# DLRM tower: embedding lookups, pairwise feature dots and a three-layer MLP

A Trainium2 kernel in raw Bass, and a series of changes to it. Each change is traced through the code, then its result is given.

Seven small tables are looked up by one-hot matmuls into `acc`, the other tables by indirect DMAs whose rows the tensor engine transposes through `turn`; ScalarE copies both into `feat_t`. For each tile of 128 batch rows, `gram_unit` writes dot products into `dots[0]` and `dots[1]` in turn, and `copy_first` on ScalarE and `fold` on VectorE gather the wanted pairs into `gram`. VectorE transposes and packs them, the tensor engine turns them through `bank(...)`, and three layers follow in `acc`, `acc2` and `acc3`. Each `dots` tensor spans two PSUM banks: `bank(i)` is the first, and `acc2[i]` lies in the second, where `acc3` is partition 0 of `acc2[0]`. Every engine runs its own block, and counted semaphores alone order the engines against each other.

## The inputs

The reference program's inputs, by name, type and shape:

~~~text
r_bottom_output: float32 [512, 128]
ids: int32 [512, 26]
tbl_0: float32 [1000, 128]
tbl_1: float32 [1250, 128]
tbl_2: float32 [12500, 128]
tbl_3: float32 [125000, 128]
tbl_4: float32 [1250, 128]
tbl_5: float32 [1000, 128]
tbl_6: float32 [1250, 128]
tbl_7: float32 [1000, 128]
tbl_8: float32 [1250, 128]
tbl_9: float32 [12500, 128]
tbl_10: float32 [1250, 128]
tbl_11: float32 [1250, 128]
tbl_12: float32 [1250, 128]
tbl_13: float32 [1000, 128]
tbl_14: float32 [12500, 128]
tbl_15: float32 [1000, 128]
tbl_16: float32 [12500, 128]
tbl_17: float32 [1250, 128]
tbl_18: float32 [12500, 128]
tbl_19: float32 [1000, 128]
tbl_20: float32 [1000, 128]
tbl_21: float32 [1000, 128]
tbl_22: float32 [1000, 128]
tbl_23: float32 [12500, 128]
tbl_24: float32 [1250, 128]
tbl_25: float32 [1250, 128]
W_top1: float32 [479, 512]
b_top1: float32 [512]
W_top2: float32 [512, 256]
b_top2: float32 [256]
W_top3: float32 [256, 1]
~~~

## The kernel

This version passes the check below.

~~~python
import concourse.bass as bass
from concourse import mybir
from contextlib import ExitStack
LOOKED_UP = 7
CHUNKS = 8
def split_tables(rows):
    fit = [i for i, n in enumerate(rows) if n == min(rows) and n % CHUNKS == 0 and n // CHUNKS <= 128]
    looked_up = fit[:LOOKED_UP]
    return [i for i in range(len(rows)) if i not in looked_up], looked_up
def dlrm_tower_kernel(nc, r_dram, ids_dram, tables, w1_pairs_dram, w1_bottom_dram, b1_dram, w2_dram, b2_dram,
                      w3_dram, y_dram):
    fp32, fp32r, fp16, i32 = mybir.dt.float32, mybir.dt.float32r, mybir.dt.float16, mybir.dt.int32
    ALU = mybir.AluOpType
    ACT = mybir.ActivationFunctionType
    BATCH, NTAB = ids_dram.shape
    D = r_dram.shape[1]
    NF = NTAB + 1
    GATHERED, LOOKUPS = split_tables([t.shape[0] for t in tables])
    NX = len(LOOKUPS)
    NGF = 1 + len(GATHERED)
    ROWS = tables[LOOKUPS[0]].shape[0]
    RP = ROWS // CHUNKS
    FP = 32
    TB = 128
    TILES = BATCH // TB
    SG = TB // FP
    NQ = TB // SG
    HALF = NF // 2
    KC = HALF + 1
    CH = 3
    KR = KC * NF // CH
    H1 = w1_bottom_dram.shape[1]
    H2 = w2_dram.shape[1]
    O1, O2 = H1 // 128, H2 // 128
    OB = O1 // 2
    GRP = 4
    GROUPS = [list(range(a, min(a + GRP, NGF))) for a in range(0, NGF, GRP)]
    NG = len(GROUPS)
    ALL = [(t, g) for t in range(TILES) for g in range(NG)]
    LAG = 1
    EARLY = NX - LAG
    UQ = 8
    UNITS = NQ // UQ
    BANK = 512
    ctx = ExitStack()
    with ctx:
        def sb(name, shape, dt=fp32):
            return ctx.enter_context(nc.sbuf_tensor(name, shape, dt))
        def sem(name):
            return ctx.enter_context(nc.semaphore(name))
        ids_all = sb("ids_all", [TB, TILES, NTAB], i32)
        ids_half = sb("ids_half", [TB, TILES, NX], fp16)
        raw = sb("raw", [TB, TILES, NGF, D])
        feat_t = sb("feat_t", [D, TILES, NQ, SG, FP])
        gram = sb("gram", [128, NQ, KC])
        pairs = sb("pairs", [TB, KC, FP])
        packed = sb("packed", [TB, KC, NF])
        pairs_t = sb("pairs_t", [KR, CH, TB])
        w1_pairs = sb("w1_pairs", [KR, CH, H1])
        w1_bottom = sb("w1_bottom", [D, H1])
        w2 = sb("w2", [128, O1, H2])
        w3 = sb("w3", [128, O2])
        b1 = sb("b1", [128, O1])
        b2 = sb("b2", [128, O2])
        h1 = sb("h1", [128, O1, TB])
        h2 = sb("h2", [128, O2, TB])
        y_row = sb("y_row", [1, BATCH])
        ident = sb("ident", [128, 128])
        ident_half = sb("ident_half", [128, 128], fp16)
        second = sb("second", [128, UQ, HALF], i32)
        row_int = sb("row_int", [RP, CHUNKS], i32)
        row_no = sb("row_no", [RP, CHUNKS])
        act_warm = sb("act_warm", [128, 1])
        NSTAGE = 3
        table = [sb(f"table{i}", [RP, CHUNKS * D]) for i in range(NSTAGE)]
        high = [sb(f"high{i}", [RP, CHUNKS * D], fp32r) for i in range(2)]
        low = [sb(f"low{i}", [RP, CHUNKS * D], fp32r) for i in range(2)]
        ids_row = [sb(f"ids_row{i}", [RP, BATCH]) for i in range(2)]
        onehot = [sb(f"onehot{i}", [RP, CHUNKS, BATCH], fp32r) for i in range(2)]
        turn = [ctx.enter_context(nc.psum_tensor(f"turn{i}", [128, BANK], fp32)) for i in range(2)]
        dots = [ctx.enter_context(nc.psum_tensor(f"dots{i}", [128, UQ, 128], fp32)) for i in range(2)]
        acc = [ctx.enter_context(nc.psum_tensor(f"acc{i}", [128, BANK], fp32)) for i in range(2)]
        def bank(i):
            return dots[i][:, 0:BANK // 128, :].rearrange("p a b -> p (a b)")
        ids_in = sem("ids_in")
        bottom_in = sem("bottom_in")
        table_in = [sem(f"table_in{i}") for i in range(NSTAGE)]
        tower_in = sem("tower_in")
        group_in = [sem(f"group_in{t}_{g}") for t, g in ALL]
        pool_set = sem("pool_set")
        ident_ready = sem("ident_ready")
        mask_quadrant = sem("mask_quadrant")
        lookup_consts = sem("lookup_consts")
        mask_ready = sem("mask_ready")
        padding_ready = sem("padding_ready")
        high_ready = sem("high_ready")
        low_ready = sem("low_ready")
        ids_spread = sem("ids_spread")
        ids_row_ready = sem("ids_row_ready")
        onehot_ready = sem("onehot_ready")
        looked_up = sem("looked_up")
        lookup_copied = sem("lookup_copied")
        turned = sem("turned")
        group_copied = sem("group_copied")
        unit_done = sem("unit_done")
        first_copied = sem("first_copied")
        folded = sem("folded")
        pairs_ready = sem("pairs_ready")
        packed_ready = sem("packed_ready")
        pairs_turned = sem("pairs_turned")
        pairs_t_act = sem("pairs_t_act")
        pairs_t_dve = sem("pairs_t_dve")
        acc1_done = sem("acc1_done")
        h1_act = sem("h1_act")
        h1_dve = sem("h1_dve")
        acc2_done = sem("acc2_done")
        h2_ready = sem("h2_ready")
        y_done = sem("y_done")
        y_ready = sem("y_ready")
        y_out = sem("y_out")
        TOWER = 6 * 16
        acc2 = [dots[i][:, BANK // 128:, :].rearrange("p a b -> p (a b)")[:, 0:TB] for i in range(2)]
        acc3 = dots[0][0:1, BANK // 128, 0:TB]
        def groups_beside(t):
            return range(max(EARLY, (t + 1) * NG), min((t + 2) * NG, len(ALL)))
        block = ctx.enter_context(nc.Block())
        @block.sync
        def _(sp):
            def load_table(x):
                source = tables[LOOKUPS[x]].rearrange("(p c) d -> p (c d)", c=CHUNKS)
                sp.dma_start(table[x % NSTAGE][:], source).then_inc(table_in[x % NSTAGE], 16)
            sp.dma_start(ids_all[:], ids_dram.rearrange("(t p) f -> p t f", p=TB)).then_inc(ids_in, 16)
            for x in range(NSTAGE):
                load_table(x)
            sp.dma_start(raw[:, :, 0, :], r_dram.rearrange("(t p) d -> p t d", p=TB)).then_inc(bottom_in, 16)
            for x in range(NSTAGE, NX):
                sp.wait_ge(low_ready, x - NSTAGE + 1)
                load_table(x)
            sp.dma_start(w1_pairs[:], w1_pairs_dram.rearrange("(c k) n -> k c n", c=CH)).then_inc(tower_in, 16)
            sp.dma_start(w1_bottom[:], w1_bottom_dram).then_inc(tower_in, 16)
            sp.dma_start(w2[:], w2_dram.rearrange("(c p) n -> p c n", p=128)).then_inc(tower_in, 16)
            with nc.allow_non_contiguous_dma(reason="one column of a few hundred values, once"):
                sp.dma_start(w3[:], w3_dram.rearrange("(c p) one -> p (c one)", p=128)).then_inc(tower_in, 16)
                sp.dma_start(b1[:], b1_dram.rearrange("(c p) -> p c", p=128)).then_inc(tower_in, 16)
                sp.dma_start(b2[:], b2_dram.rearrange("(c p) -> p c", p=128)).then_inc(tower_in, 16)
            sp.wait_ge(y_ready, TILES)
            sp.dma_start(y_dram, y_row[:]).then_inc(y_out, 16)
            sp.wait_ge(y_out, 16)
        @block.gpsimd
        def _(pool):
            nc.gpsimd.memset(ident[:], 1.0)
            nc.gpsimd.memset(second[0:FP], 1).then_inc(pool_set, 1)
            pool.wait_ge(pool_set, 1)
            nc.gpsimd.affine_select(out=ident[:], in_=ident[:], compare_op=ALU.is_equal, fill=0.0, base=0,
                                    pattern=[[-1, 128]], channel_multiplier=1).then_inc(ident_ready, 1)
            nc.gpsimd.iota(row_int[:], pattern=[[1, CHUNKS]], base=0, channel_multiplier=CHUNKS).then_inc(ident_ready, 1)
            nc.gpsimd.affine_select(out=second[0:FP], in_=second[0:FP], compare_op=ALU.is_gt, fill=0.0, base=0,
                                    pattern=[[0, UQ], [-1, HALF]], channel_multiplier=1).then_inc(pool_set, 1)
            pool.wait_ge(pool_set, 2)
            nc.gpsimd.affine_select(out=second[0:FP], in_=second[0:FP], compare_op=ALU.is_ge, fill=0.0, base=HALF,
                                    pattern=[[0, UQ], [1, HALF]], channel_multiplier=-1).then_inc(mask_quadrant, 1)
            pool.wait_ge(ids_in, 16)
            for k, (t, g) in enumerate(ALL):
                for f in GROUPS[g]:
                    if f > 0:
                        i = GATHERED[f - 1]
                        nc.gpsimd.indirect_dma_start(
                            out=raw[:, t, f, :], out_offset=None, in_=tables[i],
                            in_offset=bass.IndirectOffsetOnAxis(ap=ids_all[:, t, i:i + 1], axis=0),
                        ).then_inc(group_in[k], 16)
        @block.scalar
        def _(act):
            nc.scalar.activation(act_warm[:], nc.const_aps.tensor(0.0, (128, 1)), ACT.Relu)
            def take_high(x):
                act.wait_ge(table_in[x % NSTAGE], 16 * (x // NSTAGE + 1))
                if x >= 2:
                    act.wait_ge(looked_up, x - 1)
                nc.scalar.copy(high[x % 2][:], table[x % NSTAGE][:]).then_inc(high_ready, 1)
            def copy_ids_row(x):
                act.wait_ge(ids_spread, x + 1)
                if x >= 2:
                    act.wait_ge(onehot_ready, CHUNKS * (x - 1))
                nc.scalar.copy(ids_row[x % 2][:], bank(x % 2)[0:RP, :]).then_inc(ids_row_ready, 1)
            def copy_lookup(x):
                act.wait_ge(looked_up, x + 1)
                nc.scalar.copy(feat_t[:, :, :, :, NGF + x].rearrange("d t q s -> d t s q"),
                               acc[x % 2][:].rearrange("d (t s q) -> d t s q", t=TILES, s=SG)).then_inc(lookup_copied, 1)
            def copy_group(k):
                t, g = ALL[k]
                fs = GROUPS[g]
                act.wait_ge(turned, k + 1)
                nc.scalar.copy(feat_t[:, t, :, :, fs[0]:fs[-1] + 1].rearrange("d q s f -> d f s q"),
                               turn[k % 2][:, 0:len(fs) * TB].rearrange("d (f s q) -> d f s q", s=SG, q=NQ),
                               ).then_inc(group_copied, 1)
            def copy_first(t, u):
                act.wait_ge(unit_done, t * UNITS + u + 1)
                for s in range(SG):
                    own = slice(s * FP, (s + 1) * FP)
                    nc.scalar.copy(gram[own, u * UQ:(u + 1) * UQ, :],
                                   dots[u % 2][own, :, s * NF:s * NF + KC]).then_inc(first_copied, 1)
            def relu1(t):
                act.wait_ge(acc1_done, 2 * t + 1)
                for o in range(OB):
                    last = nc.scalar.activation(h1[:, o, :], acc[0][:, o * TB:(o + 1) * TB], ACT.Relu,
                                                bias=b1[:, o:o + 1])
                last.then_inc(h1_act, 1)
            def relu2(t):
                for o in range(O2):
                    act.wait_ge(acc2_done, t * O2 + o + 1)
                    nc.scalar.activation(h2[:, o, :], acc2[o], ACT.Relu, bias=b2[:, o:o + 1]).then_inc(h2_ready, 1)
            for x in range(2):
                take_high(x)
                copy_ids_row(x)
            for x in range(NX):
                copy_lookup(x)
                if x + 2 < NX:
                    take_high(x + 2)
                    copy_ids_row(x + 2)
                if x >= LAG:
                    copy_group(x - LAG)
            for k in range(EARLY, NG):
                copy_group(k)
            act.wait_ge(tower_in, TOWER)
            for t in range(TILES):
                for u in range(UNITS):
                    copy_first(t, u)
                if t > 0:
                    relu2(t - 1)
                act.wait_ge(pairs_turned, 2 * t + 1)
                nc.scalar.copy(pairs_t[:, 0, :], bank(0)[0:KR, 0:TB]).then_inc(pairs_t_act, 1)
                between = groups_beside(t)
                for k in between[:3]:
                    copy_group(k)
                relu1(t)
                for k in between[3:]:
                    copy_group(k)
            relu2(TILES - 1)
        @block.vector
        def _(dve):
            def clear_padding(t):
                nc.vector.memset(feat_t[:, t, :, :, NF:FP], 0.0).then_inc(padding_ready, 1)
            clear_padding(0)
            clear_padding(1)
            dve.wait_ge(ids_in, 16)
            dve.wait_ge(ident_ready, 2)
            for x, i in enumerate(LOOKUPS):
                nc.vector.tensor_copy(ids_half[:, :, x:x + 1], ids_all[:, :, i:i + 1])
            nc.vector.tensor_copy(row_no[:], row_int[:])
            nc.vector.tensor_copy(ident_half[:], ident[:]).then_inc(lookup_consts, 1)
            for x in range(NX):
                dve.wait_ge(high_ready, x + 1)
                nc.vector.tensor_tensor(low[x % 2][:], table[x % NSTAGE][:], high[x % 2][:].bitcast(fp32),
                                        ALU.subtract).then_inc(low_ready, 1)
                dve.wait_ge(ids_row_ready, x + 1)
                if x == 0:
                    dve.wait_ge(lookup_consts, 1)
                if x >= 2:
                    dve.wait_ge(looked_up, x - 1)
                for c in range(CHUNKS):
                    nc.vector.tensor_scalar(onehot[x % 2][:, c, :], ids_row[x % 2][:], row_no[:, c:c + 1], None,
                                            ALU.is_equal).then_inc(onehot_ready, 1)
            dve.wait_ge(mask_quadrant, 1)
            for s in range(1, SG):
                nc.vector.tensor_copy(second[s * FP:(s + 1) * FP], second[0:FP]).then_inc(mask_ready, 1)
            dve.wait_ge(mask_ready, SG - 1)
            def fold(t, u):
                for s in range(SG):
                    own = slice(s * FP, (s + 1) * FP)
                    dve.wait_ge(first_copied, (t * UNITS + u) * SG + s + 1)
                    last = nc.vector.copy_predicated(gram[own, u * UQ:(u + 1) * UQ, 0:HALF], second[own],
                                                     dots[u % 2][own, :, s * NF + KC:(s + 1) * NF])
                last.then_inc(folded, 1)
            def copy_y(t):
                dve.wait_ge(y_done, t + 1)
                nc.vector.tensor_copy(y_row[:, t * TB:(t + 1) * TB], acc3).then_inc(y_ready, 1)
            dve.wait_ge(tower_in, TOWER)
            for t in range(TILES):
                for u in range(UNITS):
                    fold(t, u)
                if t + 2 < TILES:
                    clear_padding(t + 2)
                dve.wait_ge(folded, (t + 1) * UNITS)
                nc.vector.transpose(pairs[:], gram[:].rearrange("p q k -> p k q")).then_inc(pairs_ready, 1)
                dve.wait_ge(pairs_ready, t + 1)
                nc.vector.tensor_copy(packed[:], pairs[:, :, 0:NF]).then_inc(packed_ready, 1)
                dve.wait_ge(pairs_turned, 2 * t + 2)
                nc.vector.tensor_copy(pairs_t[:, 1:, :].rearrange("k c b -> k (c b)"),
                                      bank(1)[0:KR, 0:(CH - 1) * TB]).then_inc(pairs_t_dve, 1)
                if t > 0:
                    copy_y(t - 1)
                dve.wait_ge(acc1_done, 2 * t + 2)
                for o in range(OB, O1):
                    at = (o - OB) * TB
                    last = nc.vector.tensor_scalar(h1[:, o, :], acc[1][:, at:at + TB], b1[:, o:o + 1], 0.0,
                                                   ALU.add, ALU.max)
                last.then_inc(h1_dve, 1)
            copy_y(TILES - 1)
        @block.tensor
        def _(pe):
            def spread_ids(x):
                if x >= 2:
                    pe.wait_ge(ids_row_ready, x - 1)
                for t in range(TILES):
                    last = nc.tensor.matmul(bank(x % 2)[0:RP, t * TB:(t + 1) * TB],
                                            ids_half[:, t, x:x + 1].broadcast_to((TB, RP)), ident_half[:],
                                            start=True, stop=True)
                last.then_inc(ids_spread, 1)
            def look_up(x):
                if x >= 2:
                    pe.wait_ge(lookup_copied, x - 1)
                pe.wait_ge(low_ready, x + 1)
                for c in range(CHUNKS):
                    pe.wait_ge(onehot_ready, x * CHUNKS + c + 1)
                    for part in (high, low):
                        last = nc.tensor.matmul(acc[x % 2][:], part[x % 2][:, c * D:(c + 1) * D],
                                                onehot[x % 2][:, c, :], start=(c == 0 and part is high),
                                                stop=(c == CHUNKS - 1 and part is low))
                last.then_inc(looked_up, 1)
            def turn_group(k):
                t, g = ALL[k]
                pe.wait_ge(group_in[k], 16 * (len(GROUPS[g]) - (g == 0)))
                if k == 0:
                    pe.wait_ge(bottom_in, 16)
                if k >= 2:
                    pe.wait_ge(group_copied, k - 1)
                for i, f in enumerate(GROUPS[g]):
                    last = nc.tensor.transpose(turn[k % 2][:, i * TB:(i + 1) * TB], raw[:, t, f, :], ident[:])
                last.then_inc(turned, 1)
            def gram_unit(t, u):
                if t * UNITS + u >= 2:
                    pe.wait_ge(folded, t * UNITS + u - 1)
                for i in range(UQ):
                    q = u * UQ + i
                    last = nc.tensor.matmul(dots[u % 2][:, i, 0:SG * NF],
                                            feat_t[:, t, q].rearrange("d s f -> d (s f)"),
                                            feat_t[:, t, q, :, 0:NF], start=True, stop=True)
                last.then_inc(unit_done, 1)
            def acc1(o):
                return acc[o // OB][:, (o % OB) * TB:(o % OB + 1) * TB]
            def layer1_bottom(t):
                if t > 0:
                    pe.wait_ge(h1_act, t)
                    pe.wait_ge(h1_dve, t)
                for o in range(O1):
                    nc.tensor.matmul(acc1(o), w1_bottom[:, o * 128:(o + 1) * 128],
                                     feat_t[:, t, :, :, 0].rearrange("d q s -> d s q"),
                                     start=(o % OB == 0), stop=False, skip_group_check=True)
            def layer1_pairs(t, o, chunks):
                pe.wait_ge(pairs_t_act, t + 1)
                if chunks[-1] > 0:
                    pe.wait_ge(pairs_t_dve, t + 1)
                for c in chunks:
                    last = nc.tensor.matmul(acc1(o), w1_pairs[:, c, o * 128:(o + 1) * 128], pairs_t[:, c, :],
                                            start=False, stop=(c == CH - 1), skip_group_check=True)
                if chunks[-1] == CH - 1 and o % OB == OB - 1:
                    last.then_inc(acc1_done, 1)
            def layer2(t):
                pe.wait_ge(folded, (t + 1) * UNITS if t == TILES - 1 else (t + 2) * UNITS - 1)
                if t > 0:
                    pe.wait_ge(y_ready, t)
                pe.wait_ge(h1_act, t + 1)
                for half in range(2):
                    if half == 1:
                        pe.wait_ge(h1_dve, t + 1)
                    for o in range(O2):
                        if half == 0 and o == 1 and t < TILES - 1:
                            pe.wait_ge(folded, (t + 2) * UNITS)
                        for c in range(half * OB, (half + 1) * OB):
                            last = nc.tensor.matmul(acc2[o], w2[:, c, o * 128:(o + 1) * 128], h1[:, c, :],
                                                    start=(c == 0), stop=(c == O1 - 1))
                        if half == 1:
                            last.then_inc(acc2_done, 1)
            def layer3(t):
                for c in range(O2):
                    pe.wait_ge(h2_ready, t * O2 + c + 1)
                    last = nc.tensor.matmul(acc3, w3[:, c:c + 1], h2[:, c, :], start=(c == 0), stop=(c == O2 - 1))
                last.then_inc(y_done, 1)
            pe.wait_ge(lookup_consts, 1)
            for x in range(2):
                spread_ids(x)
            for x in range(NX):
                look_up(x)
                if x + 2 < NX:
                    spread_ids(x + 2)
                if x >= LAG:
                    turn_group(x - LAG)
            for k in range(EARLY, NG):
                turn_group(k)
            pe.wait_ge(lookup_copied, NX)
            pe.wait_ge(ids_row_ready, NX)
            pe.wait_ge(tower_in, TOWER)
            for t in range(TILES):
                pe.wait_ge(group_copied, (t + 1) * NG)
                pe.wait_ge(padding_ready, t + 1)
                if t > 1:
                    pe.wait_ge(y_ready, t - 1)
                for u in range(UNITS):
                    gram_unit(t, u)
                layer1_bottom(t)
                if t > 0:
                    layer2(t - 1)
                pe.wait_ge(packed_ready, t + 1)
                pe.wait_ge(folded, (t + 1) * UNITS)
                for c in range(CH):
                    dst = bank(0)[0:KR, 0:TB] if c == 0 else bank(1)[0:KR, (c - 1) * TB:c * TB]
                    last = nc.tensor.transpose(dst, packed[:].rearrange("b k f -> b (k f)")[:, c * KR:(c + 1) * KR],
                                               ident[:])
                    if c != 1:
                        last.then_inc(pairs_turned, 1)
                if t > 0:
                    layer3(t - 1)
                between = groups_beside(t)
                for k in between[:2]:
                    turn_group(k)
                for o in range(O1):
                    layer1_pairs(t, o, [0])
                for o in range(O1):
                    layer1_pairs(t, o, range(1, CH))
                    for k in between[2 + o:3 + o]:
                        turn_group(k)
            layer2(TILES - 1)
            layer3(TILES - 1)
def pair_rows(order):
    features = len(order)
    half = features // 2
    rows, places = [], []
    for k in range(half + 1):
        for f in range(features):
            if k < half and k < f <= k + half:
                other = k + half + 1
            elif 1 <= (k - f) % features <= half:
                other = k
            else:
                continue
            a, b = sorted((order[f], order[other]))
            rows.append(a * features - a * (a + 1) // 2 + b - a - 1)
            places.append(k * features + f)
    return rows, places
def kernel(**inputs):
    import numpy as np
    import concourse.bacc as bacc
    from concourse.bass_utils import run_bass_kernel_spmd
    features = np.asarray(inputs["ids"]).shape[1] + 1
    gathered, looked_up = split_tables([np.asarray(inputs[f"tbl_{i}"]).shape[0] for i in range(features - 1)])
    order = [0] + [i + 1 for i in gathered + looked_up]
    n_pairs = features * (features - 1) // 2
    rows, places = pair_rows(order)
    w1 = np.asarray(inputs["W_top1"])
    w1_pairs = np.zeros(((features // 2 + 1) * features, w1.shape[1]), w1.dtype)
    w1_pairs[places] = w1[rows]
    names = ["r_bottom_output", "ids"] + [f"tbl_{i}" for i in range(features - 1)]
    arrays = {n: np.ascontiguousarray(inputs[n]) for n in names}
    arrays["w1_pairs"] = w1_pairs
    arrays["w1_bottom"] = np.ascontiguousarray(w1[n_pairs:])
    for n in ("b_top1", "W_top2", "b_top2", "W_top3"):
        arrays[n] = np.ascontiguousarray(inputs[n])
    nc = bacc.Bacc("TRN2", target_bir_lowering=False, num_devices=1)
    ap = {n: nc.dram_tensor(f"in_{n}", a.shape, mybir.dt.from_np(a.dtype), kind="ExternalInput").ap()
          for n, a in arrays.items()}
    batch = arrays["ids"].shape[0]
    y = nc.dram_tensor("y", (1, batch), mybir.dt.float32, kind="ExternalOutput").ap()
    dlrm_tower_kernel(nc, ap["r_bottom_output"], ap["ids"], [ap[f"tbl_{i}"] for i in range(features - 1)],
                      ap["w1_pairs"], ap["w1_bottom"], ap["b_top1"], ap["W_top2"], ap["b_top2"], ap["W_top3"], y)
    got = run_bass_kernel_spmd(nc, [{f"in_{n}": a for n, a in arrays.items()}], core_ids=[0])
    return got.results[0]["y"].reshape(batch, 1)
~~~

## The check

Each version is built for the chip and then run in the instruction-level simulator with its race detector on. The run must end, and the outputs must be finite and agree with the reference within bounds. A version can fail by a data race (a PSUM bank conflict among them), a semaphore race, a deadlock, NaN or inf, wrong values, a read of memory that it has not written, or a refusal by the build. The simulator fills memory that was never written with NaN and refuses most reads of bytes that still belong to an earlier tile.

## Change 1, to the kernel above

~~~diff
--- before.py
+++ after.py
@@ -391,7 +391,6 @@
             pe.wait_ge(tower_in, TOWER)
             for t in range(TILES):
                 pe.wait_ge(group_copied, (t + 1) * NG)
-                pe.wait_ge(padding_ready, t + 1)
                 if t > 1:
                     pe.wait_ge(y_ready, t - 1)
                 for u in range(UNITS):
~~~

The change removes the tensor engine's wait on `padding_ready` at the top of each tile, so nothing waits on that semaphore any more. Two things are to be checked: whether other waits order `clear_padding(0)` and `clear_padding(1)` before the `gram_unit` reads of `feat_t`, and whether the later waits on vector-engine semaphores do the same for each `clear_padding(t + 2)`.

`gram_unit` takes all FP columns of `feat_t[:, t, q]` as its stationary operand, padding included. VectorE's first two instructions are the memsets of tiles 0 and 1. Behind them stand the copies into `ids_half`, `row_no` and `ident_half`, the last of which increments `lookup_consts`, and the tensor engine's first line is `pe.wait_ge(lookup_consts, 1)`. The Trainium skill's page "PSUM — Partial Sum Buffer" calls VectorE's queue a strict FIFO, so both memsets are complete by the time that later copy's increment arrives. Both memsets have landed.

The 512 columns of `acc` make TILES 4, so `clear_padding(t + 2)` runs for t = 0 and 1. Behind it VectorE runs `nc.vector.transpose`, waits for it with `dve.wait_ge(pairs_ready, t + 1)`, and runs the copy that increments `packed_ready`. The tensor engine waits `pe.wait_ge(packed_ready, t + 1)` in tile t and reads that padding in tile t + 2. Count 1 covers tile 2, and count 2 covers tile 3.

These columns have no earlier reader, and ScalarE writes only columns below NF. `padding_ready` climbs to 4 with no waiter, which blocks nothing.

Verdict: it passes the check.

Result: the version passed the check.

## Change 2, on top of change 1

~~~diff
--- before.py
+++ after.py
@@ -108,8 +108,7 @@
         pairs_ready = sem("pairs_ready")
         packed_ready = sem("packed_ready")
         pairs_turned = sem("pairs_turned")
-        pairs_t_act = sem("pairs_t_act")
-        pairs_t_dve = sem("pairs_t_dve")
+        pairs_t_ready = sem("pairs_t_ready")
         acc1_done = sem("acc1_done")
         h1_act = sem("h1_act")
         h1_dve = sem("h1_dve")
@@ -226,21 +225,13 @@
                     copy_first(t, u)
                 if t > 0:
                     relu2(t - 1)
-                act.wait_ge(pairs_turned, 2 * t + 1)
-                nc.scalar.copy(pairs_t[:, 0, :], bank(0)[0:KR, 0:TB]).then_inc(pairs_t_act, 1)
-                between = groups_beside(t)
-                for k in between[:3]:
+                for k in groups_beside(t):
                     copy_group(k)
                 relu1(t)
-                for k in between[3:]:
-                    copy_group(k)
             relu2(TILES - 1)
         @block.vector
         def _(dve):
-            def clear_padding(t):
-                nc.vector.memset(feat_t[:, t, :, :, NF:FP], 0.0).then_inc(padding_ready, 1)
-            clear_padding(0)
-            clear_padding(1)
+            nc.vector.memset(feat_t[:, :, :, :, NF:FP], 0.0).then_inc(padding_ready, 1)
             dve.wait_ge(ids_in, 16)
             dve.wait_ge(ident_ready, 2)
             for x, i in enumerate(LOOKUPS):
@@ -277,17 +268,15 @@
             for t in range(TILES):
                 for u in range(UNITS):
                     fold(t, u)
-                if t + 2 < TILES:
-                    clear_padding(t + 2)
                 dve.wait_ge(folded, (t + 1) * UNITS)
                 nc.vector.transpose(pairs[:], gram[:].rearrange("p q k -> p k q")).then_inc(pairs_ready, 1)
                 dve.wait_ge(pairs_ready, t + 1)
                 nc.vector.tensor_copy(packed[:], pairs[:, :, 0:NF]).then_inc(packed_ready, 1)
-                dve.wait_ge(pairs_turned, 2 * t + 2)
-                nc.vector.tensor_copy(pairs_t[:, 1:, :].rearrange("k c b -> k (c b)"),
-                                      bank(1)[0:KR, 0:(CH - 1) * TB]).then_inc(pairs_t_dve, 1)
                 if t > 0:
                     copy_y(t - 1)
+                dve.wait_ge(pairs_turned, t + 1)
+                nc.vector.tensor_copy(pairs_t[:].rearrange("k c b -> k (c b)"),
+                                      bank(0)[0:KR, 0:CH * TB]).then_inc(pairs_t_ready, 1)
                 dve.wait_ge(acc1_done, 2 * t + 2)
                 for o in range(OB, O1):
                     at = (o - OB) * TB
@@ -345,31 +334,26 @@
                     nc.tensor.matmul(acc1(o), w1_bottom[:, o * 128:(o + 1) * 128],
                                      feat_t[:, t, :, :, 0].rearrange("d q s -> d s q"),
                                      start=(o % OB == 0), stop=False, skip_group_check=True)
-            def layer1_pairs(t, o, chunks):
-                pe.wait_ge(pairs_t_act, t + 1)
-                if chunks[-1] > 0:
-                    pe.wait_ge(pairs_t_dve, t + 1)
-                for c in chunks:
-                    last = nc.tensor.matmul(acc1(o), w1_pairs[:, c, o * 128:(o + 1) * 128], pairs_t[:, c, :],
-                                            start=False, stop=(c == CH - 1), skip_group_check=True)
-                if chunks[-1] == CH - 1 and o % OB == OB - 1:
-                    last.then_inc(acc1_done, 1)
+            def layer1_pairs(t):
+                pe.wait_ge(pairs_t_ready, t + 1)
+                for o in range(O1):
+                    for c in range(CH):
+                        last = nc.tensor.matmul(acc1(o), w1_pairs[:, c, o * 128:(o + 1) * 128], pairs_t[:, c, :],
+                                                start=False, stop=(c == CH - 1), skip_group_check=True)
+                    if o % OB == OB - 1:
+                        last.then_inc(acc1_done, 1)
             def layer2(t):
                 pe.wait_ge(folded, (t + 1) * UNITS if t == TILES - 1 else (t + 2) * UNITS - 1)
-                if t > 0:
-                    pe.wait_ge(y_ready, t)
                 pe.wait_ge(h1_act, t + 1)
-                for half in range(2):
-                    if half == 1:
-                        pe.wait_ge(h1_dve, t + 1)
-                    for o in range(O2):
-                        if half == 0 and o == 1 and t < TILES - 1:
-                            pe.wait_ge(folded, (t + 2) * UNITS)
-                        for c in range(half * OB, (half + 1) * OB):
-                            last = nc.tensor.matmul(acc2[o], w2[:, c, o * 128:(o + 1) * 128], h1[:, c, :],
-                                                    start=(c == 0), stop=(c == O1 - 1))
-                        if half == 1:
-                            last.then_inc(acc2_done, 1)
+                for o in range(O2):
+                    if o == 1 and t < TILES - 1:
+                        pe.wait_ge(folded, (t + 2) * UNITS)
+                    for c in range(O1):
+                        if o == 0 and c == OB:
+                            pe.wait_ge(h1_dve, t + 1)
+                        last = nc.tensor.matmul(acc2[o], w2[:, c, o * 128:(o + 1) * 128], h1[:, c, :],
+                                                start=(c == 0), stop=(c == O1 - 1))
+                    last.then_inc(acc2_done, 1)
             def layer3(t):
                 for c in range(O2):
                     pe.wait_ge(h2_ready, t * O2 + c + 1)
@@ -398,25 +382,16 @@
                 layer1_bottom(t)
                 if t > 0:
                     layer2(t - 1)
+                    layer3(t - 1)
+                for k in groups_beside(t):
+                    turn_group(k)
                 pe.wait_ge(packed_ready, t + 1)
-                pe.wait_ge(folded, (t + 1) * UNITS)
                 for c in range(CH):
-                    dst = bank(0)[0:KR, 0:TB] if c == 0 else bank(1)[0:KR, (c - 1) * TB:c * TB]
-                    last = nc.tensor.transpose(dst, packed[:].rearrange("b k f -> b (k f)")[:, c * KR:(c + 1) * KR],
+                    last = nc.tensor.transpose(bank(0)[0:KR, c * TB:(c + 1) * TB],
+                                               packed[:].rearrange("b k f -> b (k f)")[:, c * KR:(c + 1) * KR],
                                                ident[:])
-                    if c != 1:
-                        last.then_inc(pairs_turned, 1)
-                if t > 0:
-                    layer3(t - 1)
-                between = groups_beside(t)
-                for k in between[:2]:
-                    turn_group(k)
-                for o in range(O1):
-                    layer1_pairs(t, o, [0])
-                for o in range(O1):
-                    layer1_pairs(t, o, range(1, CH))
-                    for k in between[2 + o:3 + o]:
-                        turn_group(k)
+                last.then_inc(pairs_turned, 1)
+                layer1_pairs(t)
             layer2(TILES - 1)
             layer3(TILES - 1)
 def pair_rows(order):
~~~

The change clears all padding in one memset, turns all pair chunks through `bank(0)` with one vector copy, reorders the tile loop, and drops the `y_ready` wait in `layer2`. Two things are to be checked: whether `packed_ready` alone ensures that `bank(0)` is free for the transposes, and whether `copy_y(TILES - 2)` has read `acc3` before `layer2(TILES - 1)` writes `acc2[0]`.

`bank(0)` is the first bank of `dots[0]`, which units 0 and 2 of a tile fill. The readers of those units are `copy_first` on ScalarE and `fold` on VectorE, and each `fold` waits for the matching `first_copied`. VectorE then waits `dve.wait_ge(folded, (t + 1) * UNITS)`, transposes, waits for `pairs_ready` and only then runs the copy that increments `packed_ready`. So `packed_ready` at t + 1 implies that both engines have finished with the bank. The earlier copy out of `bank(0)` was awaited through `pairs_t_ready` in `layer1_pairs(t - 1)`, and 3 × 128 columns fit in 512.

In the last tile `copy_y(TILES - 2)` stands on VectorE directly before the copy into `pairs_t`. `layer1_pairs` waits for that copy with `pe.wait_ge(pairs_t_ready, t + 1)`, and `layer2(TILES - 1)` follows it. The Trainium skill's page "PSUM — Partial Sum Buffer" calls VectorE's queue a strict FIFO, so `acc3` has been read by the time the later copy's increment arrives. For the other tiles `pe.wait_ge(y_ready, t - 1)` at the loop's top covers `copy_y(t - 2)`.

Verdict: it passes the check.

Result: the version passed the check.

## Change 3, to the kernel above

~~~diff
--- before.py
+++ after.py
@@ -356,8 +356,6 @@
                     last.then_inc(acc1_done, 1)
             def layer2(t):
                 pe.wait_ge(folded, (t + 1) * UNITS if t == TILES - 1 else (t + 2) * UNITS - 1)
-                if t > 0:
-                    pe.wait_ge(y_ready, t)
                 pe.wait_ge(h1_act, t + 1)
                 for half in range(2):
                     if half == 1:
~~~

The change removes the wait on `y_ready` from `layer2`, leaving the one at the top of the tile loop. Two things are to be checked: whether the loop's wait orders `copy_y` before each `layer2(t - 1)` call that overwrites `acc3` through `acc2[0]`, and whether the waits remaining before the first half of `layer2(TILES - 1)` order it after `copy_y(TILES - 2)`.

When `layer2(t - 1)` runs inside tile t, the latest `copy_y` before it is `copy_y(t - 2)`, which raises `y_ready` to t - 1. The loop's top line `pe.wait_ge(y_ready, t - 1)` asks for exactly that count when t > 1, and `layer2(0)` follows no `copy_y`. The calls inside the loop are ordered.

The 512 columns of `acc` make TILES 4, so the last such wait, at t = 3, asks for 2. `layer2(3)` runs after the loop, and the reader before it is `copy_y(2)`, whose increment is the third. VectorE runs `copy_y(2)` after its copy into `pairs_t` and before its `h1` work. `layer2(3)` waits for `folded` at 16, from before that copy, and for `h1_act`, from ScalarE. `pairs_t_dve` in `layer1_pairs` reaches only the copy, and `layer2` awaits `h1_dve` only at `half == 1`.

So the first matmul of half 0 writes `acc2[0]` while `copy_y(2)` may still read partition 0 of the same columns. The Trainium skill's page "PSUM — Partial Sum Buffer" makes such an overlap a collision.

Verdict: it fails with a data race.

Result: the version failed with a data race.

~~~text
PsumBankConflict: PSUM bank conflict (core 0): PE WRITE(dots0) and the earlier DVE READ(dots0) both use PSUM bank 3, partitions 0-31, and nothing orders them: the earlier instruction is DVE instruction #164 and engine PE is only synchronized with DVE instructions through #163. Two engines may not access one 2048-byte PSUM bank within the same 32-partition quadrant at the same time, reads included and whether or not their bytes overlap (here partitions 0-0 on DVE and 0-127 on PE): the bank is one single-ported RAM per partition and the hardware does not arbitrate. On trn2 the NEFF runs to completion and NRT reports TRAINIUM_NC_ERROR_TYPE_PSUM_COLLISION (NRT_EXEC_COMPLETED_WITH_ERR, code 1004), a colliding read can return corrupted data and a colliding Activation or DVE write is mostly dropped; measured for every pairing of a PE write, an Activation read or write and a DVE read or write in one block, clean across quadrants and across banks. Order the two with a semaphore wait, or put them on different banks. (neuron-cc's scheduler fences such pairs, in a pass concourse does not run; Tile serializes the accesses to each PSUM bank.)
[cut]
~~~
